# A change to a kernel

A Trainium2 kernel in raw Bass. Each change is traced through the code before it is run; then its result is given, and at the end why.

## The inputs

The reference program's inputs, by name, type and shape:

~~~text
x: float32 [1, 384, 384, 128]
L0_conv_norm_a: float32 [128]
L0_conv_norm_b: float32 [128]
L0_conv_Wl: float32 [128, 128]
L0_conv_bl: float32 [128]
L0_conv_Wr: float32 [128, 128]
L0_conv_br: float32 [128]
L0_conv_Wlg: float32 [128, 128]
L0_conv_blg: float32 [128]
L0_conv_Wrg: float32 [128, 128]
L0_conv_brg: float32 [128]
L0_conv_Wog: float32 [128, 128]
L0_conv_bog: float32 [128]
L0_conv_on_a: float32 [128]
L0_conv_on_b: float32 [128]
L0_conv_Wo: float32 [128, 128]
L0_conv_bo: float32 [128]
L0_ffn_gate_w: float32 [64, 128]
L0_ffn_gate_b: float32 [64]
L0_ffn_weight1: float32 [64, 129, 512]
L0_ffn_weight2: float32 [64, 513, 128]
~~~

## The kernel

This version passes the check below. Parts that the changes do not touch are left out, as marked.

~~~python
import math
from contextlib import ExitStack
import numpy as np
import concourse.bass as bass
from concourse import mybir
FP32 = mybir.dt.float32
BF16 = mybir.dt.bfloat16
F32R = mybir.dt.float32r
U32 = mybir.dt.uint32
I32 = mybir.dt.int32
ALU = mybir.AluOpType
ACT = mybir.ActivationFunctionType
AXX = mybir.AxisListType.X
P = 128
CHUNK = 512
TILES = CHUNK // P
CENTRED = 5
TOP = 8
PARTS = 3
P_BITS = 7
TILE_BITS = 3
STEP_BITS = P_BITS + TILE_BITS
EPS_CONV_IN = 1e-6
EPS = 1e-5
def shifted(i, b, k):
    return i + (b + k) // 2, (b + k) % 2
def in_range(i, b, k, steps):
    return not isinstance(i, int) or 0 <= 2 * i + b + k < steps
def mark(per_step, step, k):
    return per_step * (step + 2) + k
def chunk_mark(per_chunk, chunk, k):
    return per_chunk * (chunk + 4) + k
def settle(engine, tick):
    engine.sem_inc(tick, 1)
def pairs(engine, steps, body, drain=0, cuts=(), lead=2):
    first, last = lead, steps // 2 - 2
    for i in range(first):
        body(i)
    edges = [first + (last - first) * n // (len(cuts) + 1) for n in range(len(cuts) + 2)]
    for n in range(len(cuts) + 1):
        if edges[n] < edges[n + 1]:
            with engine.Fori(edges[n], edges[n + 1]) as i:
                body(i)
        if n < len(cuts):
            cuts[n]()
    for i in range(last, steps // 2 + drain):
        body(i)
def quads(engine, steps, body, drain=0):
    last = steps // 4 - 1
    body(0)
    with engine.Fori(1, last) as j:
        body(j)
    for j in range(last, steps // 4 + drain):
        body(j)
def shifted4(j, r, k):
    return j + (r + k) // 4, (r + k) % 4
def in_range4(j, r, k, steps):
    return not isinstance(j, int) or 0 <= 4 * j + r + k < steps
def halves_of(j, r):
    return 2 * j + r // 2, r % 2
def build(nc, x, norm_a, norm_b, Wl, bl, Wr, br, Wlg, blg, Wrg, brg, Wog, bog, on_a, on_b, Wo, bo,
          gate_w, gate_b, weight1, weight2, out):
    STEPS, DIM = x.shape[0], x.shape[3]
    EXPERTS, _, HIDDEN = weight1.shape
    TOKENS = STEPS * 2 * CHUNK
    GRID = math.isqrt(TOKENS)
    assert GRID * GRID == TOKENS
    NT = GRID // P
    HC = HIDDEN // P
    PICKS = TOP * EXPERTS
    GROUPS = PICKS // P
    BAND = 32
    BANDS = P // BAND
    SIDE = EXPERTS // BANDS
    WGROUP = 2 * BANDS
    WLOADS = EXPERTS // WGROUP
    KR = 2 * PARTS * PARTS
    out_rows = out.rearrange("s p t d -> (s p t) d")
    left_d = nc.dram_tensor("left_d", (DIM, TOKENS), FP32, kind="Internal").ap()
    right_d = nc.dram_tensor("right_d", (DIM, TOKENS), FP32, kind="Internal").ap()
    gate_d = nc.dram_tensor("gate_d", (DIM, TOKENS), FP32, kind="Internal").ap()
    mixed_d = nc.dram_tensor("mixed_d", (DIM, TOKENS), FP32, kind="Internal").ap()
    stat_d = nc.dram_tensor("stat_d", (2 * PARTS, TOKENS), BF16, kind="Internal").ap()
    picks_d = nc.dram_tensor("picks_d", (TOP, EXPERTS), FP32, kind="Internal").ap()
    with ExitStack() as ctx:
        def sb(name, shape, dt=FP32):
            return ctx.enter_context(nc.sbuf_tensor(name, shape, dt))
        def sem(name):
            return ctx.enter_context(nc.semaphore(name))
        W1_WORDS = EXPERTS * HIDDEN
        arena = sb("arena", [P, W1_WORDS])
        used = [0]
        def carve(pattern, **dims):
            size = int(np.prod(list(dims.values())))
            view = arena[:, used[0]:used[0] + size].rearrange(f"p ({pattern}) -> p {pattern}", **dims)
            used[0] += size
            return view
# ... lines 98 to 116 left out
        assert used[0] <= W1_WORDS
        w1_sb = arena[:, :].rearrange("p (j g n) -> p j g n", j=SIDE, g=BANDS)
        w2_in_w1 = arena[:, :].rearrange("p (j g c n) -> p j g c n", j=SIDE, g=BANDS, c=HC)
        late_arena = arena[:, W1_WORDS - 8 * CHUNK:].rearrange("p (k b h n) -> p k b h n", k=2, b=2, h=2)
        gated = late_arena[:, 0]
        summed = late_arena[:, 1].rearrange("p b h (c d) -> p b h c d", c=TILES)
        with ExitStack() as stage1_ctx:
            def early(name, shape, dt=FP32):
                return stage1_ctx.enter_context(nc.sbuf_tensor(name, shape, dt))
# ... lines 126 to 128 left out
        HI, LO = range(2)
        with ExitStack() as stage2_ctx:
            lr_parts = [stage2_ctx.enter_context(nc.sbuf_tensor(f"{name}_parts", [P, 2, 2, NT, GRID], F32R))
                        for name in ("left", "right")]
        LEFT, RIGHT = range(2)
        work = sb("work", [P, 2 * WGROUP * HIDDEN])
        tail_used = [WGROUP * HIDDEN]
        def tail(size):
            tail_used[0] += size
            assert tail_used[0] <= 2 * WGROUP * HIDDEN
            return work[:, tail_used[0] - size:tail_used[0]]
# ... lines 140 to 142 left out
        ys = wv[:, 3].rearrange("p b h (c d) -> p b h c d", c=TILES)
        w2_in_work = work[:, 0:WGROUP * HIDDEN].rearrange("p (j g c n) -> p j g c n", j=2, g=BANDS, c=HC)
        yt = sb("yt", [P, 2, 2, CHUNK])
        expo = sb("expo", [P, CHUNK])
        statrow = sb("statrow", [P, 4, 2, CHUNK], BF16)
        CANDS = STEPS * TOP
        WINDOWS = SIDE * BAND
        late = sb("late", [P, max(4 * CANDS, 2 * BANDS * WINDOWS) + max(CANDS, PICKS)])
        rstd_tok = late[:, 0:CANDS]
        cand = late[:, CANDS:2 * CANDS].rearrange("p (s k) -> p s k", k=TOP)
        cidx = late[:, 2 * CANDS:3 * CANDS].rearrange("p (s k) -> p s k", k=TOP)
        place = late[:, 3 * CANDS:4 * CANDS]
        base = late[:, 4 * CANDS:5 * CANDS].rearrange("p (s k) -> p s k", k=TOP)
        junk = late[:, max(4 * CANDS, 2 * BANDS * WINDOWS):]
        csum = sb("csum", [P, STEPS])
        wo_sb = sb("wo_sb", [P, DIM])
        cols = sb("cols", [P, 9])
        A_COL, B_COL, BLG, BL, BRG, BR, BOG, ONA = range(8)
# ... lines 161 to 171 left out
        MEAN, SQUARES = 1, 2
        def mean_of(b, t):
            return bn[:, b, t // 2, t % 2, MEAN:MEAN + 1]
        def over_tiles(v):
            return v.rearrange("p (q t) -> p q t", t=2)
        def two_tiles(v):
            return v.rearrange("p t d -> p d t")
        def six(v):
            return v.rearrange("p t k -> p (t k)")
# ... lines 181 to 222 left out
        def windows(words):
            return words.rearrange("p (g w) -> p g w", g=BANDS)
        def diagonal(w):
            return w[:, :, 0:(SIDE - 1) * (BAND + 1) + 1:BAND + 1]
        win1 = windows(yt[:, :, :, :].rearrange("p b h n -> p (b h n)"))
        win2_words = (arena[:, W1_WORDS - 2 * BANDS * WINDOWS:], late[:, 0:2 * BANDS * WINDOWS])
        win2 = [windows(win2_words[c // 2][:, c % 2 * BANDS * WINDOWS:(c % 2 + 1) * BANDS * WINDOWS]) for c in range(HC)]
        pick_row = sb("pick_row", [P, 2, TOP])
        b1_row = tail(HIDDEN)
# ... lines 232 to 236 left out
        banks = ctx.enter_context(nc.psum_tensor("banks", [P, 8, CHUNK], FP32))
        ps = [banks[:, n] for n in range(8)]
        HT_BANK = (3, 4, 6, 7)
# ... lines 240 to 279 left out
        s_rtc = sem("s_rtc")
        s_oin = [sem(f"s_oin{b}") for b in range(2)]
        s_x3 = [sem(f"s_x3{b}") for b in range(2)]
        s_sin = [sem(f"s_sin{r}") for r in range(4)]
        s_rc = sem("s_rc")
        s_c3 = sem("s_c3")
        s_w3 = sem("s_w3")
        s_g3 = sem("s_g3")
        s_z3 = sem("s_z3")
        s_r3 = sem("s_r3")
        s_zr = sem("s_zr")
        s_ra = sem("s_ra")
        s_v3 = sem("s_v3")
        s_n3 = sem("s_n3")
        s_y3 = sem("s_y3")
        s_t3 = sem("s_t3")
        s_p3 = sem("s_p3")
        s_l3 = sem("s_l3")
        s_m3 = sem("s_m3")
        s_k3 = sem("s_k3")
        s_e3 = sem("s_e3")
        s_q3 = sem("s_q3")
        s_ost = [sem(f"s_ost{b}") for b in range(2)]
        s_w1 = sem("s_w1")
        s_w2 = [sem(f"s_w2{n}") for n in range(WLOADS)]
        s_b1 = sem("s_b1")
        s_pack = sem("s_pack")
        s_hi = sem("s_hi")
        s_nm = sem("s_nm")
        s_we = sem("s_we")
        s_pick = sem("s_pick")
        s_rows = sem("s_rows")
        s_pst = sem("s_pst")
        s_all = sem("s_all")
        s_ri = sem("s_ri")
        s_gat = sem("s_gat")
        s_gvar = sem("s_gvar")
        s_gr = sem("s_gr")
        s_yg = sem("s_yg")
        s_pool = sem("s_pool")
        s_pl = sem("s_pl")
        s_h1 = sem("s_h1")
        s_pre = sem("s_pre")
        s_hid = sem("s_hid")
        s_ht = sem("s_ht")
        s_win = sem("s_win")
        s_clear = sem("s_clear")
# ... lines 327 to 332 left out
        def by_channel(t, h=None):
            return t.rearrange("c (s n) -> c s n", n=2 * CHUNK)
# ... lines 335 to 342 left out
        N_CONST = 5 + 1 + 8 + 1
        N_CONST2 = 3 * PARTS + 2 + BANDS
        N_POOL0 = 17
        block = ctx.enter_context(nc.Block())
        @block.sync
        def _(sp):
            def load_x(i, b):
                sp.wait_ge(s_xhat, mark(1, 2 * i + b - 2, 1))
                sp.wait_ge(s_xhp, mark(1, 2 * i + b - 2, 1))
                sp.dma_start(xin[:, b], x[2 * i + b]).then_inc(s_xin[b], 16)
# ... lines 353 to 369 left out
            sp.wait_ge(s_pool0, N_POOL0)
            for g in range(BANDS):
                sp.dma_start(b2_row[BAND * g:BAND * g + SIDE, :], weight2[SIDE * g:SIDE * (g + 1), HIDDEN, :]).then_inc(s_const2, 16)
            def stage1(i):
                for b in range(2):
                    s = 2 * i + b
                    if in_range(i, b, 4, STEPS):
                        load_x(*shifted(i, b, 4))
                    sp.wait_ge(s_prod, mark(4, s, 3))
                    sp.dma_start(left_w[:, s, :], left_sb[:, b]).then_inc(s_lst[b], 16)
                    sp.wait_ge(s_prod, mark(4, s, 4))
                    sp.dma_start(right_w[:, s, :], right_sb[:, b]).then_inc(s_rst[b], 16)
                    sp.wait_ge(s_sig, mark(6, s, 6))
                    sp.dma_start(gate_w_d[:, s, :], gate_sb[:, b]).then_inc(s_gst[b], 16)
            pairs(sp, STEPS, stage1)
            for b in range(2):
                sp.wait_ge(s_lst[b], 16 * (STEPS // 2))
                sp.wait_ge(s_rst[b], 16 * (STEPS // 2))
            def load_channel(i, b):
                sp.wait_ge(s_lo2, mark(2, 2 * i + b - 2, 2))
                sp.dma_start(rch[:, b], right_r[2 * i + b]).then_inc(s_right[b], 16)
                sp.dma_start(lch[:, b], left_r[2 * i + b]).then_inc(s_left[b], 16)
            def stage2(i):
                for b in range(2):
                    if in_range(i, b, 2, DIM):
                        load_channel(*shifted(i, b, 2))
                    if in_range(i, b, -1, DIM):
                        store_mixed(*shifted(i, b, -1))
            def store_mixed(i, b):
                sp.wait_ge(s_ev, mark(2, 2 * i + b, 1))
                sp.dma_start(mixed_w[2 * i + b], mix[:, b]).then_inc(s_mst[b], 16)
            load_channel(0, 0)
            load_channel(0, 1)
            pairs(sp, DIM, stage2, drain=1)
            for b in range(2):
                sp.wait_ge(s_mst[b], 16 * (DIM // 2))
                sp.wait_ge(s_gst[b], 16 * (STEPS // 2))
            def load_mixed(i, b):
                s = 2 * i + b
                sp.wait_ge(s_g3, mark(2, s - 2, 2))
                sp.dma_start(ot[:, b], mixed_r[s]).then_inc(s_oin[b], 16)
                sp.dma_start(gt[:, b], gate_r[s]).then_inc(s_oin[b], 16)
            def load_parts(j, r):
                s = 4 * j + r
                if not isinstance(j, int) or j > 0:
                    sp.wait_ge(s_z3, mark(2, s - 4, 2))
                settle(sp, s_tick_sp)
                sp.dma_start(statrow[0:KR, r], stat_r[s].broadcast_to([PARTS, 2 * PARTS, 2 * CHUNK])).then_inc(s_sin[r], 16)
            def load_x3(i, b):
                sp.dma_start(wv[:, 2, b].rearrange("p h (c d) -> p (h c) d", c=TILES), x[2 * i + b]).then_inc(s_x3[b], 16)
            def store_result(i, b):
                s = 2 * i + b
                sp.wait_ge(s_r3, mark(1, s, 1))
                sp.wait_ge(s_ra, mark(1, s, 1))
                settle(sp, s_tick_sp)
                sp.dma_start(out[s], late_arena[:, 1, b].rearrange("p h (c d) -> p (h c) d", c=TILES)).then_inc(s_ost[b], 16)
            def stage3(j):
                for r in range(4):
                    if in_range4(j, r, 3, STEPS):
                        load_parts(*shifted4(j, r, 3))
                    if in_range4(j, r, 2, STEPS):
                        load_mixed(*halves_of(*shifted4(j, r, 2)))
                    if in_range4(j, r, -1, STEPS):
                        store_result(*halves_of(*shifted4(j, r, -1)))
                    if in_range4(j, r, 1, STEPS):
                        load_x3(*halves_of(*shifted4(j, r, 1)))
# ... lines 436 to 443 left out
            for r in range(3):
                load_parts(0, r)
            quads(sp, STEPS, stage3, drain=1)
            w2_view = weight2[:, 0:HIDDEN, :].rearrange("(g j) (p c) n -> j p g (c n)", g=BANDS, c=HC)
            def load_w2(n):
                for j in range(2):
                    dst = w2_in_work[:, j] if n < 1 else w2_in_w1[:, 2 * n - 2 + j]
                    sp.dma_start(dst.rearrange("p g c n -> p g (c n)"), w2_view[2 * n + j]).then_inc(s_w2[n], 16)
            for b in range(2):
                sp.wait_ge(s_ost[b], 16 * (STEPS // 2))
            sp.wait_ge(s_t3, mark(2, STEPS - 1, 2))
            sp.wait_ge(s_clear, 1)
            for g in range(BANDS):
                sp.dma_start(b1_row[BAND * g:BAND * g + SIDE, :], weight1[SIDE * g:SIDE * (g + 1), DIM, :]).then_inc(s_b1, 16)
            load_w2(0)
            sp.wait_ge(s_pack, 1)
            sp.dma_start(pack_hi[:, :], pack[EXPERTS:2 * EXPERTS, :]).then_inc(s_hi, 16)
            sp.wait_ge(s_pick, 1)
            for hh in range(2):
                for kind in range(2):
                    sp.dma_start(rowpick[EXPERTS * hh:EXPERTS * (hh + 1), kind, :],
                                 pick[:, kind, hh:TOP:2],
                                 allow_slow_non_contiguous=True).then_inc(s_rows, 16)
            sp.dma_start(picks_d.rearrange("k e -> e k"), pick[:, 0, :],
                         allow_slow_non_contiguous=True).then_inc(s_pst, 16)
            sp.wait_ge(s_pst, 16)
            sp.dma_start(allpick[:, :], picks_d.rearrange("(o k) e -> o (k e)", o=1).broadcast_to([P, PICKS])).then_inc(s_all, 16)
            for g in range(BANDS):
                sp.dma_start(pick_row[BAND * g:BAND * g + SIDE, :, :], pick[SIDE * g:SIDE * (g + 1), :, :]).then_inc(s_prow, 16)
            for n in range(1, WLOADS):
                sp.wait_ge(s_h1, n + 1)
                load_w2(n)
        @block.gpsimd
        def _(pool):
            made = [0]
            def alone(instruction):
                made[0] += 1
                instruction.then_inc(s_pool0, 1)
                pool.wait_ge(s_pool0, made[0])
            alone(nc.gpsimd.memset(ident[:, :], 0.0))
            alone(nc.gpsimd.memset(sel[:, :], 0.0))
            alone(nc.gpsimd.memset(mhalf[:, :], -0.5))
            alone(nc.gpsimd.memset(half_off[0:EXPERTS, :], 0.0))
            alone(nc.gpsimd.memset(half_off[EXPERTS:P, :], float(CHUNK)))
            alone(nc.gpsimd.memset(exact[:, 1, :], 0.0))
            alone(nc.gpsimd.memset(rowsign[:, :], 1.0))
            alone(nc.gpsimd.memset(b2_row[:, :], 0.0))
            alone(nc.gpsimd.memset(pick_row[:, :, :], -1.0))
            alone(nc.gpsimd.memset(statrow[:, :, :, :], 0.0))
            alone(nc.gpsimd.memset(coef[:, :, :], 0.0))
            alone(nc.gpsimd.affine_select(out=ident[:, :], in_=ident[:, :], compare_op=ALU.not_equal, fill=1.0,
                                          base=0, pattern=[[-1, P]], channel_multiplier=1))
            for shift in (0, EXPERTS):
                alone(nc.gpsimd.affine_select(out=sel[:, :], in_=sel[:, :], compare_op=ALU.not_equal, fill=1.0,
# ... lines 498 to 504 left out
            def rstd(i, b):
                pool.wait_ge(s_var, mark(1, 2 * i + b, 1))
                nc.gpsimd.tensor_tensor(rs[:, b], vv[:, b], mhalf[:, 0:2 * TILES], ALU.pow).then_inc(s_rstd, 1)
            def centre_rest(i, b):
                pool.wait_ge(s_rstd, mark(1, 2 * i + b, 1))
                pool.wait_ge(s_xt, mark(2, 2 * i + b - 2, 2))
                settle(pool, s_tick_pool)
                for t in range(CENTRED, 2 * TILES):
                    last = nc.gpsimd.tensor_scalar(xhat[:, b, t], xin[:, b, t], mean_of(b, t),
                                                   rs[:, b, t:t + 1], ALU.subtract, ALU.mult)
                last.then_inc(s_xhp, 1)
            def low_half(i, b, c):
                pool.wait_ge(s_xn, chunk_mark(1, 2 * (2 * i + b) + c, 1))
                nc.gpsimd.tensor_tensor(x_parts[:, LO, b, c], xn[:, b, c], x_parts[:, HI, b, c], ALU.subtract).then_inc(s_lo, 1)
            def stage1(i):
                for b in range(2):
                    if in_range(i, b, 2, STEPS):
                        centre_rest(*shifted(i, b, 2))
                    if in_range(i, b, 1, STEPS):
                        low_half(*shifted(i, b, 1), 0)
                    if in_range(i, b, 3, STEPS):
                        rstd(*shifted(i, b, 3))
                    if in_range(i, b, 1, STEPS):
                        low_half(*shifted(i, b, 1), 1)
# ... lines 529 to 534 left out
            low_half(0, 0, 1)
            pairs(pool, STEPS, stage1)
            pool.wait_ge(s_setup, 3)
            for a in range(PARTS):
                pool.dma_start(coef[2 * PARTS * a:2 * PARTS * (a + 1), :, :], exact_p[:, a]).then_inc(s_coef, 16)
            def columns(i, b):
                s = 2 * i + b
                pool.wait_ge(s_r3, mark(1, s - 2, 1))
                pool.wait_ge(s_zr, mark(1, s - 2, 1))
                nc.gpsimd.tensor_copy(rcol[:, b], rstd_tok[:, bass.ds(s * 2 * TILES, 2 * TILES)]).then_inc(s_rc, 1)
            def gate(i, b):
                for h in range(2):
                    pool.wait_ge(s_w3, mark(2, 2 * i + b, h + 1))
                    nc.gpsimd.tensor_tensor(gated[:, b, h], gated[:, b, h], gt[:, b, h], ALU.mult).then_inc(s_g3, 1)
            def residual_rest(i, b):
                pool.wait_ge(s_x3[b], 16 * (i + 1))
                pool.wait_ge(s_zr, mark(1, 2 * i + b, 1))
                half = late_arena[:, 1, b, 1]
                nc.gpsimd.tensor_tensor(half, half, wv[:, 2, b, 1], ALU.add).then_inc(s_ra, 1)
            def negate_max(i, b):
                pool.wait_ge(s_e3, mark(1, 2 * i + b - 2, 1))
                pool.wait_ge(s_m3, mark(2, 2 * i + b, 1))
                settle(pool, s_tick_pool)
                nc.gpsimd.tensor_scalar(negmax[:, b], mx[:, b, 0:1], -1.0, 0.0, ALU.mult, ALU.add).then_inc(s_k3, 1)
            def keep(i):
                pool.wait_ge(s_m3, mark(2, 2 * i + 1, 2))
                nc.gpsimd.tensor_copy(cand[:, bass.ds(2 * i, 2), :], mx[:, :, :])
                nc.gpsimd.tensor_copy(cidx[:, bass.ds(2 * i, 2), :], ix[:, :, :]).then_inc(s_q3, 1)
            def scales(i, b):
                s = 2 * i + b
                pool.wait_ge(s_v3, mark(1, s, 1))
                pool.wait_ge(s_y3, mark(2, s - 2, 2))
                nc.gpsimd.tensor_tensor(rs[:, b], vv[:, b], mhalf[:, 0:2 * TILES], ALU.pow).then_inc(s_n3, 1)
            def stage3(i):
                for b in range(2):
                    if in_range(i, b, 1, STEPS):
                        columns(*shifted(i, b, 1))
                        gate(*shifted(i, b, 1))
                    if in_range(i, b, -4, STEPS):
                        negate_max(*shifted(i, b, -4))
                        if b:
                            keep(i - 2)
                    if in_range(i, b, -1, STEPS):
                        scales(*shifted(i, b, -1))
                    if in_range(i, b, 0, STEPS):
                        residual_rest(i, b)
            pool.wait_ge(s_rtc, NT * NT)
            columns(0, 0)
            gate(0, 0)
            pairs(pool, STEPS, stage3, drain=2)
            for b in range(2):
                pool.wait_ge(s_ost[b], 16 * (STEPS // 2))
            pool.wait_ge(s_t3, mark(2, STEPS - 1, 2))
            nc.gpsimd.memset(b1_row, 0.0).then_inc(s_clear, 1)
            alone(nc.gpsimd.memset(earlier, 1.0))
            alone(nc.gpsimd.affine_select(out=earlier, in_=earlier, compare_op=ALU.is_gt, fill=0.0,
                                          base=PICKS - P, pattern=[[-1, 2 * PICKS - P]], channel_multiplier=1))
            pool.wait_ge(s_l3, mark(2, STEPS - 1, 2))
            nc.gpsimd.memset(yt[:, :, :, :], 0.0).then_inc(s_clear, 1)
            pool.wait_ge(s_ri, 1)
            for g in range(GROUPS):
                pool.indirect_dma_start(xg[:, g, :], None, out_rows, bass.IndirectOffsetOnAxis(rowidx[:, g:g + 1], 0)).then_inc(s_gat, 16)
            nc.gpsimd.memset(win2_words[1], 0.0).then_inc(s_clear, 1)
            pool.wait_ge(s_gvar, 1)
            nc.gpsimd.tensor_tensor(rs[:, 0, 0:GROUPS], vv[:, 0, 0:GROUPS], mhalf[:, 0:GROUPS], ALU.pow).then_inc(s_gr, 1)
            pool.wait_ge(s_h1, 1)
            nc.gpsimd.memset(win2_words[0], 0.0).then_inc(s_clear, 1)
            pool.wait_ge(s_new, GROUPS)
            for g in range(GROUPS):
                pool.indirect_dma_start(out_rows, bass.IndirectOffsetOnAxis(scatidx[:, g:g + 1], 0), yg[:, g, :], None,
                                        bounds_check=TOKENS - 1, oob_is_err=False).then_inc(s_scat, 16)
            pool.wait_ge(s_scat, 16 * GROUPS)
        @block.scalar
        def _(act):
            act.sem_inc(s_xn, 2 * 2)
            act.sem_inc(s_sig, 2 * 6)
            act.sem_inc(s_ev, 2 * 2)
            act.sem_inc(s_hi2, 2 * 2)
            act.sem_inc(s_y3, 2 * 2)
            act.sem_inc(s_zr, 2)
            act.sem_inc(s_p3, 2 * 2)
            act.sem_inc(s_e3, 2)
            act.wait_ge(s_const, 16 * N_CONST)
            def scaled(i, b, c):
                n = 2 * (2 * i + b) + c
                act.wait_ge(s_xt, chunk_mark(1, n, 1))
                act.wait_ge(s_lo, chunk_mark(1, n - 4, 1))
                act.wait_ge(s_proj, chunk_mark(5, n - 4, 5))
                for dst in (xn[:, b, c], x_parts[:, HI, b, c]):
                    last = nc.scalar.activation(dst, ps[c][:, :], ACT.Identity, bias=cols[:, B_COL:B_COL + 1],
                                                scale=cols[:, A_COL:A_COL + 1])
                last.then_inc(s_xn, 1)
# ... lines 627 to 643 left out
            scaled(0, 0, 1)
            pairs(act, STEPS, stage1)
            def high_halves(i, b):
                act.wait_ge(s_right[b], 16 * (i + 1))
                act.wait_ge(s_mix, mark(1, 2 * i + b - 2, 1))
                nc.scalar.copy(lr_parts[RIGHT][:, HI, b], rch[:, b]).then_inc(s_hi2, 1)
                act.wait_ge(s_left[b], 16 * (i + 1))
                nc.scalar.copy(lr_parts[LEFT][:, HI, b], lch[:, b]).then_inc(s_hi2, 1)
            def stage2(i):
                for b in range(2):
                    if in_range(i, b, 1, DIM):
                        high_halves(*shifted(i, b, 1))
                    if in_range(i, b, -1, DIM):
                        evacuate(*shifted(i, b, -1))
            def evacuate(i, b):
                d = 2 * i + b
                act.wait_ge(s_mst[b], 16 * i)
                act.wait_ge(s_acc, mark(1, d - 2, 1))
                act.wait_ge(s_mix, mark(1, d, 1))
                mixed = banks[:, NT * b:NT * (b + 1), 0:GRID]
                nc.scalar.activation(mix[:, b], mixed, ACT.Copy, scale=1.0 / GRID).then_inc(s_ev, 1)
                nc.scalar.activation(mixsq[:, b], mixed, ACT.Square, scale=1.0 / GRID).then_inc(s_ev, 1)
            high_halves(0, 0)
            pairs(act, DIM, stage2, drain=1)
            for t in range(NT):
                act.wait_ge(s_mom, t + 1)
                nc.scalar.activation(rstd_map[:, t], sum2[:, t], ACT.Sqrt).then_inc(s_sq, 1)
            rstd_grid = rstd_tok.rearrange("p (i c) -> p i c", c=NT)
            for t in range(NT):
                for c in range(NT):
                    n = t * NT + c
                    act.wait_ge(s_rtp, n + 1)
                    nc.scalar.copy(rstd_grid[:, t * P:(t + 1) * P, c], ps[n % 2][:, 0:P]).then_inc(s_rtc, 1)
            act.wait_ge(s_mix, mark(1, DIM - 1, 1))
            act.wait_ge(s_acc, mark(1, DIM - 1, 1))
            act.wait_ge(s_stst, 16 * 2 * PARTS)
            act.wait_ge(s_rtp, NT * NT)
            for b in range(2):
                act.wait_ge(s_mst[b], 16 * (DIM // 2))
                act.wait_ge(s_gst[b], 16 * (STEPS // 2))
                act.wait_ge(s_lst[b], 16 * (STEPS // 2))
                act.wait_ge(s_rst[b], 16 * (STEPS // 2))
            w1_view = weight1[:, 0:DIM, :].rearrange("(g j) p n -> j p g n", g=BANDS)
            def load_w1(n):
                j, first = n // 2, BANDS // 2 * (n % 2)
                some = slice(first, first + BANDS // 2)
                act.dma_start(w1_sb[:, j, some], w1_view[j, :, some]).then_inc(s_w1, 16)
            def exponentials(i, b):
                s = 2 * i + b
                act.wait_ge(s_m3, mark(2, s, 2))
                act.wait_ge(s_k3, mark(1, s, 1))
                act.wait_ge(s_e3, mark(1, s - 1, 1))
                nc.scalar.activation(expo[:, :], ps[6 + b][:, :], ACT.Exp, bias=negmax[:, b],
                                     accum_out=csum[:, bass.ds(s, 1)]).then_inc(s_e3, 1)
            def scale_rest(i, b):
                s = 2 * i + b
                act.wait_ge(s_rc, mark(1, s, 1))
                act.wait_ge(s_ost[b], 16 * i)
                act.wait_ge(s_y3, mark(2, s - 2, 2))
                act.wait_ge(s_z3, mark(2, s, 2))
                for c in range(TILES):
                    last = nc.scalar.activation(summed[:, b, 1, c], ps[3][:, c * P:(c + 1) * P], ACT.Copy,
                                                scale=rcol[:, b, TILES + c:TILES + c + 1])
                last.then_inc(s_zr, 1)
            def copy_transposed(i, b):
                s = 2 * i + b
                act.wait_ge(s_l3, mark(2, s - 2, 2))
                for h in range(2):
                    act.wait_ge(s_t3, mark(2, s, h + 1))
                    nc.scalar.copy(yt[:, b, h], ps[4 + h][:, :]).then_inc(s_p3, 1)
            def normalise(i, b):
                s = 2 * i + b
                act.wait_ge(s_n3, mark(1, s, 1))
                act.wait_ge(s_t3, mark(2, s - 2, 2))
                for h in range(2):
                    for c in range(TILES):
                        k = TILES * h + c
                        last = nc.scalar.activation(ys[:, b, h, c], summed[:, b, h, c], ACT.Copy, scale=rs[:, b, k:k + 1])
                    last.then_inc(s_y3, 1)
            def stage3(i):
                for b in range(2):
                    if in_range(i, b, 0, STEPS):
                        scale_rest(i, b)
                    if in_range(i, b, -4, STEPS):
                        exponentials(*shifted(i, b, -4))
                    if in_range(i, b, -1, STEPS):
                        normalise(*shifted(i, b, -1))
                    if in_range(i, b, -2, STEPS):
                        copy_transposed(*shifted(i, b, -2))
            cuts = [lambda n=n: load_w1(n) for n in range(4 * (WLOADS - 1))]
            pairs(act, STEPS, stage3, drain=2, cuts=cuts)
            act.wait_ge(s_z3, mark(2, STEPS - 1, 2))
            for b in range(2):
                act.wait_ge(s_ost[b], 16 * (STEPS // 2))
            for n in range(4 * (WLOADS - 1), 4 * WLOADS):
                load_w1(n)
            act.wait_ge(s_nm, 1)
            nc.scalar.activation(wexp[:, :], cand[:, :, 0], ACT.Exp, bias=negm[:, :]).then_inc(s_we, 1)
            act.wait_ge(s_nm, 2)
            nc.scalar.activation(zscale[:, :], both[:, 0, 0:2 * TOP:TOP], ACT.Exp, bias=negbest[:, :]).then_inc(s_we, 1)
            nc.scalar.activation(pick[:, 1, :], best[:, :], ACT.Exp, bias=negbest[:, :]).then_inc(s_we, 1)
            act.wait_ge(s_pre, 1)
            nc.scalar.activation(hid, hid, ACT.Gelu).then_inc(s_hid, 1)
        @block.vector
        def _(dve):
            chain = [0]
            def link(instruction):
                chain[0] += 1
                instruction.then_inc(s_dve, 1)
                dve.wait_ge(s_dve, chain[0])
            for s_, n in ((s_bn, 1), (s_var, 1), (s_xhat, 1), (s_prod, 4), (s_acc, 1),
                          (s_w3, 2), (s_r3, 1), (s_v3, 1), (s_m3, 2)):
                dve.sem_inc(s_, 2 * n)
            for s_, n in ((s_lo2, 2), (s_rstd, 1), (s_xhp, 1), (s_lo, 2), (s_rc, 1), (s_g3, 2), (s_ra, 1), (s_n3, 1), (s_k3, 1), (s_q3, 1)):
                dve.sem_inc(s_, 2 * n)
            def statistics(i, b):
                s = 2 * i + b
                dve.wait_ge(s_xin[b], 16 * (i + 1))
                dve.wait_ge(s_xhp, mark(1, s - 2, 1))
                settle(dve, s_tick_dve)
                for q in range(TILES):
                    last = nc.vector.bn_stats(six(bn[:, b, q]), two_tiles(xin[:, b, 2 * q:2 * q + 2]))
                last.then_inc(s_bn, 1)
                dve.wait_ge(s_bn, mark(1, s, 1))
                nc.vector.tensor_scalar(over_tiles(vv[:, b]), bn[:, b, :, :, SQUARES], (1.0 + EPS) / DIM, EPS_CONV_IN * EPS,
                                        ALU.mult, ALU.add).then_inc(s_var, 1)
            def centre(i, b):
                dve.wait_ge(s_rstd, mark(1, 2 * i + b, 1))
                dve.wait_ge(s_xt, mark(2, 2 * i + b - 2, 2))
                for t in range(CENTRED):
                    last = nc.vector.tensor_scalar(xhat[:, b, t], xin[:, b, t], mean_of(b, t),
                                                   rs[:, b, t:t + 1], ALU.subtract, ALU.mult)
                last.then_inc(s_xhat, 1)
            def product(i, b, c, side):
                n = 2 * (2 * i + b) + c
                stored, bank, col, sig, dst = ((s_lst, 3, BL, sig_l, left_sb), (s_rst, 5, BR, sig_r, right_sb))[side]
                dve.wait_ge(stored[b], 16 * i)
                dve.wait_ge(s_sig, chunk_mark(3, n, side + 1))
                dve.wait_ge(s_proj, chunk_mark(5, n, 2 * side + 2))
                nc.vector.scalar_tensor_tensor(out=dst[:, b, CHUNK * c:CHUNK * (c + 1)], in0=ps[bank][:, :],
                                               scalar=cols[:, col:col + 1], in1=sig[:, c], op0=ALU.add,
                                               op1=ALU.mult).then_inc(s_prod, 1)
            def stage1(i):
                for b in range(2):
                    if in_range(i, b, 2, STEPS):
                        centre(*shifted(i, b, 2))
                    product(i, b, 0, 0)
                    product(i, b, 0, 1)
                    if in_range(i, b, 3, STEPS):
                        statistics(*shifted(i, b, 3))
                    product(i, b, 1, 0)
                    product(i, b, 1, 1)
# ... lines 796 to 809 left out
            nc.vector.memset(sum2[:, :, :], 0.0)
            pairs(dve, STEPS, stage1)
            dve.wait_ge(s_const2, 16 * N_CONST2)
            dve.wait_ge(s_pool0, N_POOL0)
# ... lines 814 to 820 left out
            def low_halves(i, b):
                for n, (side, whole) in enumerate(((RIGHT, rch), (LEFT, lch))):
                    dve.wait_ge(s_hi2, mark(2, 2 * i + b, n + 1))
                    parts = lr_parts[side]
                    nc.vector.tensor_tensor(parts[:, LO, b], whole[:, b], parts[:, HI, b], ALU.subtract).then_inc(s_lo2, 1)
            def moments(i, b):
                d = 2 * i + b
                dve.wait_ge(s_ev, mark(2, d, 1))
                dve.wait_ge(s_acc, mark(1, d - 1, 1))
                nc.vector.tensor_tensor(sum1[:, :, :], sum1[:, :, :], mix[:, b], ALU.add)
                dve.wait_ge(s_ev, mark(2, d, 2))
                nc.vector.tensor_tensor(sum2[:, :, :], sum2[:, :, :], mixsq[:, b], ALU.add).then_inc(s_acc, 1)
            def stage2(i):
                for b in range(2):
                    if in_range(i, b, 1, DIM):
                        low_halves(*shifted(i, b, 1))
                    if in_range(i, b, -1, DIM):
                        moments(*shifted(i, b, -1))
            low_halves(0, 0)
            pairs(dve, DIM, stage2, drain=1)
            dve.wait_ge(s_acc, mark(1, DIM - 1, 1))
            link(nc.vector.tensor_scalar(sum1[:, :, :], sum1[:, :, :], 1.0 / DIM, None, ALU.mult))
# ... lines 843 to 845 left out
            for t in range(NT):
                nc.vector.tensor_scalar(sum2[:, t], sum2[:, t], 0.0, EPS, ALU.max, ALU.add).then_inc(s_mom, 1)
            def split3(value, first):
                link(nc.vector.tensor_copy(split[:, first], value))
                link(nc.vector.tensor_tensor(value, value, split[:, first], ALU.subtract))
                link(nc.vector.tensor_copy(split[:, first + 1], value))
                link(nc.vector.tensor_tensor(value, value, split[:, first + 1], ALU.subtract))
                link(nc.vector.tensor_copy(split[:, first + 2], value))
            split3(sum1, 0)
            nc.vector.engine_nop().then_inc(s_split, 1)
# ... lines 856 to 865 left out
            def weighted(i, b):
                for h in range(2):
                    dve.wait_ge(s_oin[b], 32 * (i + 1))
                    dve.wait_ge(s_c3, mark(2, 2 * i + b, h + 1))
                    dve.wait_ge(s_z3, mark(2, 2 * i + b - 2, h + 1))
                    nc.vector.scalar_tensor_tensor(out=gated[:, b, h], in0=ot[:, b, h], scalar=cols[:, ONA:ONA + 1],
                                                   in1=ps[h][:, :], op0=ALU.mult, op1=ALU.add).then_inc(s_w3, 1)
            def residual(i, b):
                s = 2 * i + b
                dve.wait_ge(s_rc, mark(1, s, 1))
                dve.wait_ge(s_x3[b], 16 * (i + 1))
                dve.wait_ge(s_ost[b], 16 * i)
                dve.wait_ge(s_y3, mark(2, s - 2, 2))
                dve.wait_ge(s_z3, mark(2, s, 1))
                for c in range(TILES):
                    last = nc.vector.scalar_tensor_tensor(out=summed[:, b, 0, c], in0=ps[2][:, c * P:(c + 1) * P],
                                                          scalar=rcol[:, b, c:c + 1], in1=xs[:, b, 0, c],
                                                          op0=ALU.mult, op1=ALU.add)
                last.then_inc(s_r3, 1)
            def statistics3(i, b, h):
                summed_by = (s_r3, s_ra)[h]
                dve.wait_ge(summed_by, mark(1, 2 * i + b, 1))
                for q in range(TILES // 2):
                    last = nc.vector.bn_stats(six(bn[:, b, TILES // 2 * h + q]), two_tiles(summed[:, b, h, 2 * q:2 * q + 2]))
                if h:
                    last.then_inc(s_bn, 1)
            def moments3(i, b):
                s = 2 * i + b
                dve.wait_ge(s_bn, mark(1, STEPS + s, 1))
                dve.wait_ge(s_n3, mark(1, s - 2, 1))
                settle(dve, s_tick_dve)
                nc.vector.tensor_scalar(over_tiles(vv[:, b]), bn[:, b, :, :, SQUARES], 1.0 / DIM, EPS,
                                        ALU.mult, ALU.add).then_inc(s_v3, 1)
            def best_values(i, b):
                s = 2 * i + b
                dve.wait_ge(s_l3, mark(2, s, 2))
                dve.wait_ge(s_q3, 2 + i)
                dve.wait_ge(s_k3, mark(1, s - 2, 1))
                settle(dve, s_tick_dve)
                nc.vector.max(mx[:, b], ps[6 + b][:, :]).then_inc(s_m3, 1)
            def best_places(i, b):
                s = 2 * i + b
                dve.wait_ge(s_m3, mark(2, s, 1))
                settle(dve, s_tick_dve)
                nc.vector.max_index(ix[:, b], mx[:, b], ps[6 + b][:, :]).then_inc(s_m3, 1)
            def stage3(i):
                for b in range(2):
                    if in_range(i, b, 1, STEPS):
                        weighted(*shifted(i, b, 1))
                    if in_range(i, b, -1, STEPS):
                        statistics3(*shifted(i, b, -1), 0)
                        statistics3(*shifted(i, b, -1), 1)
                        moments3(*shifted(i, b, -1))
                    if in_range(i, b, 0, STEPS):
                        residual(i, b)
                    if in_range(i, b, -3, STEPS):
                        best_values(*shifted(i, b, -3))
                        best_places(*shifted(i, b, -3))
            weighted(0, 0)
            pairs(dve, STEPS, stage3, drain=2)
            dve.wait_ge(s_q3, 2 + STEPS // 2)
            dve.wait_ge(s_e3, mark(1, STEPS - 1, 1))
# ... lines 928 to 949 left out
            def each(v):
                return v.rearrange("p (o k) -> p o k", o=1)
            def of(v):
                return v.rearrange("p (k o) -> p k o", o=1)
# ... lines 954 to 996 left out
            dve.wait_ge(s_clear, 2)
            nc.vector.tensor_copy(diagonal(win1), ps[0][:, 0:EXPERTS].rearrange("p (g j) -> p g j", g=BANDS)).then_inc(s_pl, 1)
            dve.wait_ge(s_all, 16)
            dve.wait_ge(s_pool0, N_POOL0 + 2)
# ... lines 1001 to 1007 left out
            nc.vector.tensor_copy(scatidx[:, :], scatf[:, :])
            dve.wait_ge(s_prow, 16 * BANDS)
            for k in range(TOP):
                dst = wt if k == 0 else wtk
                link(nc.vector.tensor_scalar(dst[:, :], allpick[:, :], pick_row[:, 0, k:k + 1], pick_row[:, 1, k:k + 1],
                                             ALU.is_equal, ALU.mult))
                if k:
                    link(nc.vector.tensor_tensor(wt[:, :], wt[:, :], wtk[:, :], ALU.add))
            dve.wait_ge(s_b1, 16 * BANDS)
            dve.wait_ge(s_h1, WLOADS)
            nc.vector.tensor_tensor(hid, b1_row, ps[2][:, :], ALU.add).then_inc(s_pre, 1)
            dve.wait_ge(s_clear, 4)
            for c in range(HC):
                dve.wait_ge(s_ht, c + 1)
                nc.vector.tensor_copy(diagonal(win2[c]), ps[HT_BANK[c]][:, 0:P].rearrange(
                    "p (g w) -> p g w", g=BANDS)[:, :, 0:SIDE]).then_inc(s_win, 1)
            dve.wait_ge(s_h2, 1)
            nc.vector.tensor_tensor(eo[:, :], b2_row[:, :], ps[1][:, 0:DIM], ALU.add).then_inc(s_eo, 1)
# ... lines 1026 to 1029 left out
        def _(pe):
            for s_, n in ((s_xt, 2), (s_proj, 10), (s_mix, 1), (s_c3, 2), (s_z3, 2), (s_t3, 2), (s_l3, 2)):
                pe.sem_inc(s_, 2 * n)
            TERMS = ((LO, HI), (HI, LO), (HI, HI))
            def transposes(i, b, c):
                s, n = 2 * i + b, 2 * (2 * i + b) + c
                pe.wait_ge(s_xhat, mark(1, s, 1))
                if c:
                    pe.wait_ge(s_xhp, mark(1, s, 1))
                pe.wait_ge(s_xn, chunk_mark(1, n - 2, 1))
                for t in range(TILES):
                    last = nc.tensor.transpose(ps[c][:, t * P:(t + 1) * P], xhat[:, b, TILES * c + t], ident[:, :])
                last.then_inc(s_xt, 1)
            def projections(i, b, c):
                n = 2 * (2 * i + b) + c
                pe.wait_ge(s_lo, chunk_mark(1, n, 1))
                free = ((s_sig, 3, 1), (s_prod, 2, 1), (s_sig, 3, 2), (s_prod, 2, 2), (s_sig, 3, 3))
                for k, (reader, per, at) in enumerate(free):
                    pe.wait_ge(reader, chunk_mark(per, n - 1, at))
                    for wq, xq in TERMS:
                        last = nc.tensor.matmul(ps[2 + k][:, :], w_parts[:, wq, k], x_parts[:, xq, b, c],
                                                start=((wq, xq) == TERMS[0]), stop=((wq, xq) == TERMS[-1]))
                    last.then_inc(s_proj, 1)
            def stage1(i):
                for b in range(2):
                    for c in range(2):
                        if in_range(i, b, 1, STEPS):
                            transposes(*shifted(i, b, 1), c)
                        projections(i, b, c)
# ... lines 1059 to 1064 left out
            pe.wait_ge(s_setup, 2)
            pairs(pe, STEPS, stage1)
            pe.wait_ge(s_xn, mark(2, STEPS - 1, 2))
            pe.wait_ge(s_sig, mark(6, STEPS - 1, 6))
            pe.wait_ge(s_prod, mark(4, STEPS - 1, 4))
            def stage2(i):
                for b in range(2):
# ... lines 1072 to 1074 left out
                    for rq, lq in terms:
                        ready = {(HI, HI): (s_hi2, 2), (LO, HI): (s_lo2, 1), (HI, LO): (s_lo2, 2)}[rq, lq]
                        pe.wait_ge(ready[0], mark(2, d, ready[1]))
                        for t in range(NT):
                            for k in range(NT):
                                last = nc.tensor.matmul(
                                    ps[NT * b + t][:, 0:GRID], lr_parts[RIGHT][:, rq, b, k, t * P:(t + 1) * P],
                                    lr_parts[LEFT][:, lq, b, k], start=((rq, lq) == terms[0] and k == 0),
                                    stop=((rq, lq) == terms[-1] and k == NT - 1))
                    last.then_inc(s_mix, 1)
            pairs(pe, DIM, stage2)
            pe.wait_ge(s_ev, mark(2, DIM - 1, 2))
            pe.wait_ge(s_rmap, 1)
# ... lines 1088 to 1093 left out
            def outer(j, r):
                s = 4 * j + r
                pe.wait_ge(s_sin[r], 16 * (j + 1))
                for h in range(2):
                    pe.wait_ge(s_w3, mark(2, s - 1, h + 1))
                    nc.tensor.matmul(ps[h][:, :], coef[:, 0, :], statrow[:, r, h, :], start=True, stop=True).then_inc(s_c3, 1)
            def project(j, r):
                s, b = 4 * j + r, r % 2
                for h in range(2):
                    pe.wait_ge(s_g3, mark(2, s, h + 1))
                    pe.wait_ge((s_r3, s_zr)[h], mark(1, s - 1, 1))
                    for c in range(TILES):
                        tok = slice(c * P, (c + 1) * P)
                        nc.tensor.matmul(ps[2 + h][:, tok], gated[:, b, h, tok], wo_sb[:, :], start=True, stop=False)
                        last = nc.tensor.matmul(ps[2 + h][:, tok], statrow[:, r, h, tok], coef[:, 1, :], start=False, stop=True)
                    last.then_inc(s_z3, 1)
            def transposes3(i, b):
                s = 2 * i + b
                for h in range(2):
                    pe.wait_ge(s_y3, mark(2, s, h + 1))
                    pe.wait_ge(s_p3, mark(2, s - 1, h + 1))
                    for c in range(TILES):
                        last = nc.tensor.transpose(ps[4 + h][:, c * P:(c + 1) * P], ys[:, b, h, c], ident[:, :])
                    last.then_inc(s_t3, 1)
            def logits(i, b):
                s = 2 * i + b
                pe.wait_ge(s_e3, mark(1, s - 2, 1))
                for h in range(2):
                    pe.wait_ge(s_p3, mark(2, s, h + 1))
                    nc.tensor.matmul(ps[6 + b][EXPERTS * h:EXPERTS * (h + 1), :], gate_t[:, :], yt[:, b, h],
                                     start=True, stop=True).then_inc(s_l3, 1)
            def stage3(j):
                for r in range(4):
                    if in_range4(j, r, 1, STEPS):
                        outer(*shifted4(j, r, 1))
                    if in_range4(j, r, 0, STEPS):
                        project(j, r)
                    if in_range4(j, r, -3, STEPS):
                        logits(*halves_of(*shifted4(j, r, -3)))
                    if in_range4(j, r, -2, STEPS):
                        transposes3(*halves_of(*shifted4(j, r, -2)))
            pe.wait_ge(s_rtc, NT * NT)
            pe.wait_ge(s_coef, 16 * PARTS)
            pe.wait_ge(s_setup, 3)
            outer(0, 0)
            quads(pe, STEPS, stage3, drain=1)
            pe.wait_ge(s_r3, mark(1, STEPS - 1, 1))
            pe.wait_ge(s_zr, mark(1, STEPS - 1, 1))
            pe.wait_ge(s_p3, mark(2, STEPS - 1, 2))
            pe.wait_ge(s_e3, mark(1, STEPS - 1, 1))
            pe.wait_ge(s_yg, 1)
            for g in range(GROUPS):
                last = nc.tensor.matmul(ps[0][:, 0:EXPERTS], yg[:, g], sel[:, :], start=(g == 0), stop=(g == GROUPS - 1))
            last.then_inc(s_pool, 1)
            pe.wait_ge(s_pl, 1)
            pe.wait_ge(s_w1, 16 * 2 * SIDE)
            order = (WLOADS - 1,) + tuple(range(WLOADS - 1))
            for n in order:
                for j in (2 * n, 2 * n + 1):
                    for g in range(BANDS):
                        last = nc.tensor.matmul(ps[2][BAND * g:BAND * (g + 1), :], win1[:, g, BAND * j:BAND * (j + 1)],
                                                w1_sb[:, j, g], start=(j == 2 * order[0]), stop=(j == 2 * order[-1] + 1))
                last.then_inc(s_h1, 1)
            pe.wait_ge(s_hid, 1)
            for c in range(HC):
                nc.tensor.transpose(ps[HT_BANK[c]][:, 0:P], hid[:, c::HC], ident[:, :]).then_inc(s_ht, 1)
            pe.wait_ge(s_win, HC)
            for n in range(WLOADS):
                pe.wait_ge(s_w2[n], 32)
                for j in (2 * n, 2 * n + 1):
                    w2 = w2_in_work[:, j] if n == 0 else w2_in_w1[:, j - 2]
                    for c in range(HC):
                        for g in range(BANDS):
                            last = nc.tensor.matmul(ps[1][BAND * g:BAND * (g + 1), 0:DIM], win2[c][:, g, BAND * j:BAND * (j + 1)],
                                                    w2[:, g, c], start=(j == 0 and c == 0), stop=(j == SIDE - 1 and c == HC - 1))
            last.then_inc(s_h2, 1)
            pe.wait_ge(s_eo, 1)
            for g in range(GROUPS):
                last = nc.tensor.matmul(ps[5][:, g * DIM:(g + 1) * DIM], wt[:, g * P:(g + 1) * P], eo[:, :], start=True, stop=True)
            last.then_inc(s_del, 1)
_INS = ["x", "L0_conv_norm_a", "L0_conv_norm_b", "L0_conv_Wl", "L0_conv_bl", "L0_conv_Wr", "L0_conv_br",
        "L0_conv_Wlg", "L0_conv_blg", "L0_conv_Wrg", "L0_conv_brg", "L0_conv_Wog", "L0_conv_bog",
        "L0_conv_on_a", "L0_conv_on_b", "L0_conv_Wo", "L0_conv_bo", "L0_ffn_gate_w", "L0_ffn_gate_b",
        "L0_ffn_weight1", "L0_ffn_weight2"]
def by_step(a):
    return a.reshape(-1, 2 * TILES, P, a.shape[-1]).transpose(0, 2, 1, 3)
def by_token(a, shape):
    return np.ascontiguousarray(a.transpose(0, 2, 1, 3)).reshape(shape)
def kernel(**inputs):
# ... lines 1183 to 1186 left out
    for name in _INS:
# ... lines 1188 to 1190 left out
        args.append(nc.dram_tensor(f"in_{name}_dram", a.shape, mybir.dt.from_np(a.dtype), kind="ExternalInput").ap())
    result = nc.dram_tensor("out_0_dram", arrays["in_x_dram"].shape, FP32, kind="ExternalOutput").ap()
# ... lines 1193 to 1196 left out
~~~

## The check

Each version is built for the chip and then run in the instruction-level simulator with its race detector on. The run must end, and the outputs must be finite and agree with the reference within bounds. A version can fail by a data race, a semaphore race, a deadlock, NaN or inf, wrong values, a read of memory that it has not written, or a refusal by the build. The simulator fills memory that was never written with NaN and refuses most reads of bytes that still belong to an earlier tile.

## Change 1, to the kernel above

~~~diff
--- before.py
+++ after.py
@@ -300,7 +300,7 @@
         s_e3 = sem("s_e3")
         s_q3 = sem("s_q3")
         s_ost = [sem(f"s_ost{b}") for b in range(2)]
-        s_w1 = sem("s_w1")
+        s_w1 = [sem(f"s_w1{n}") for n in range(WLOADS)]
         s_w2 = [sem(f"s_w2{n}") for n in range(WLOADS)]
         s_b1 = sem("s_b1")
         s_pack = sem("s_pack")
@@ -471,7 +471,7 @@
             for g in range(BANDS):
                 sp.dma_start(pick_row[BAND * g:BAND * g + SIDE, :, :], pick[SIDE * g:SIDE * (g + 1), :, :]).then_inc(s_prow, 16)
             for n in range(1, WLOADS):
-                sp.wait_ge(s_h1, n + 1)
+                sp.wait_ge(s_h1, n)
                 load_w2(n)
         @block.gpsimd
         def _(pool):
@@ -685,9 +685,8 @@
                 act.wait_ge(s_rst[b], 16 * (STEPS // 2))
             w1_view = weight1[:, 0:DIM, :].rearrange("(g j) p n -> j p g n", g=BANDS)
             def load_w1(n):
-                j, first = n // 2, BANDS // 2 * (n % 2)
-                some = slice(first, first + BANDS // 2)
-                act.dma_start(w1_sb[:, j, some], w1_view[j, :, some]).then_inc(s_w1, 16)
+                for j in range(2 * n, 2 * n + 2):
+                    act.dma_start(w1_sb[:, j], w1_view[j]).then_inc(s_w1[n], 16)
             def exponentials(i, b):
                 s = 2 * i + b
                 act.wait_ge(s_m3, mark(2, s, 2))
@@ -722,6 +721,9 @@
                     last.then_inc(s_y3, 1)
             def stage3(i):
                 for b in range(2):
+                    if isinstance(i, int) and 2 * i + b == STEPS:
+                        for n in range(WLOADS - 1):
+                            load_w1(n)
                     if in_range(i, b, 0, STEPS):
                         scale_rest(i, b)
                     if in_range(i, b, -4, STEPS):
@@ -730,13 +732,11 @@
                         normalise(*shifted(i, b, -1))
                     if in_range(i, b, -2, STEPS):
                         copy_transposed(*shifted(i, b, -2))
-            cuts = [lambda n=n: load_w1(n) for n in range(4 * (WLOADS - 1))]
-            pairs(act, STEPS, stage3, drain=2, cuts=cuts)
+            pairs(act, STEPS, stage3, drain=2)
             act.wait_ge(s_z3, mark(2, STEPS - 1, 2))
             for b in range(2):
                 act.wait_ge(s_ost[b], 16 * (STEPS // 2))
-            for n in range(4 * (WLOADS - 1), 4 * WLOADS):
-                load_w1(n)
+            load_w1(WLOADS - 1)
             act.wait_ge(s_nm, 1)
             nc.scalar.activation(wexp[:, :], cand[:, :, 0], ACT.Exp, bias=negm[:, :]).then_inc(s_we, 1)
             act.wait_ge(s_nm, 2)
@@ -1146,13 +1146,12 @@
                 last = nc.tensor.matmul(ps[0][:, 0:EXPERTS], yg[:, g], sel[:, :], start=(g == 0), stop=(g == GROUPS - 1))
             last.then_inc(s_pool, 1)
             pe.wait_ge(s_pl, 1)
-            pe.wait_ge(s_w1, 16 * 2 * SIDE)
-            order = (WLOADS - 1,) + tuple(range(WLOADS - 1))
-            for n in order:
+            for n in range(WLOADS):
+                pe.wait_ge(s_w1[n], 32)
                 for j in (2 * n, 2 * n + 1):
                     for g in range(BANDS):
                         last = nc.tensor.matmul(ps[2][BAND * g:BAND * (g + 1), :], win1[:, g, BAND * j:BAND * (j + 1)],
-                                                w1_sb[:, j, g], start=(j == 2 * order[0]), stop=(j == 2 * order[-1] + 1))
+                                                w1_sb[:, j, g], start=(j == 0), stop=(j == SIDE - 1))
                 last.then_inc(s_h1, 1)
             pe.wait_ge(s_hid, 1)
             for c in range(HC):
~~~

### Trace

1. The diff, hunk by hunk.
   - Semaphores: `s_w1` becomes a list of `WLOADS` semaphores.
   - SP: the wait before `load_w2(n)`, n from 1, drops from `s_h1 >= n + 1` to `s_h1 >= n`. It guards writes into `arena` through `w2_in_w1`.
   - ACT `load_w1(n)`: it now moves both j = 2n and 2n + 1, with all `BANDS` bands, in two DMAs on `s_w1[n]`.
   - ACT `stage3`: when a Python-int step equals `STEPS`, groups 0 to `WLOADS - 2` are loaded.
   - ACT after `pairs`: the cuts are gone, and `load_w1(WLOADS - 1)` follows the waits on `s_z3` and `s_ost`.
   - PE: the group order changes from (last, 0, 1, ...) to 0, 1, ..., last. There is a wait of 32 per group, and the start and stop flags move to j = 0 and j = SIDE - 1. `ps[2]`, `win1`, `w1_sb` and `s_h1` are touched.

2. Sizes. `half_off[0:EXPERTS]` and `half_off[EXPERTS:P]`, together with `pack[EXPERTS:2 * EXPERTS]`, point to EXPERTS = 64. `HT_BANK` has four entries and `ps[2][...]` is 512 columns wide, so HIDDEN = 512 and HC = 4. Then BANDS = 4, WGROUP = 8, WLOADS = 8, SIDE = 16, WINDOWS = 16 * 32 = 512 and W1_WORDS = 32768. One j of `w1_sb` is 4 * 512 = 2048 words, so group n holds words 4096n to 4096n + 4095. Group 7 is words 28672 to 32767.

3. Semaphore list. Seven more semaphores are created. The printed ones number well under 100, but some declarations are left out, so the total cannot be formed. The hardware has 256, and growth of seven is small. No remaining printed line uses `s_w1` as a scalar.

4. Does `s_w1[n] >= 32` mean both transfers have landed? Two DMAs of 16 each add up to exactly 32. The Trainium skill's DMA page warns that intermediate values fill up from several transfers, but the wait here is for the full sum, so both are complete. Closed.

5. Does the load block fire once, and can it deadlock? `pairs` with `drain=2` runs Python-int bodies for i from STEPS/2 - 2 to STEPS/2 + 1. At i = STEPS/2, b = 0 the test holds, and at no other body does it. Inside `Fori` the index is not an int, so the test is false. Without cuts `edges` is [2, last] and a single Fori runs. The 14 DMAs have no waits of their own. PE's wait on `s_w1[0]` depends only on ACT reaching the drain, which does not depend on `s_h1`. Closed.

6. Are groups 0 to 6 free at that point? They cover words 0 to 28671. `late_arena` starts at 32768 - 4096 = 28672, so stage 3's `gated` and `summed` lie only in group 7. Stage 1 and 2 uses were guarded by the waits ahead of `stage3` (`s_mix`, `s_acc`, `s_mst`, `s_lst` and others), which remain. The loads now start later than before. Group 7 is still loaded after `s_z3` and both `s_ost`. Closed for the printed lines.

7. Shapes. `w1_sb[:, j]` is [128, 4, 512], and `w1_view[j]` is p g n, also [128, 4, 512]. Dimension 0 carries the partitions. Legal.

8. PE flags. For j = 0 each g writes its own quadrant, 32g to 32g + 31 of `ps[2]`, with start true. Later j values accumulate. By the PSUM page of the Trainium skill the bits clear per bank and quadrant, so the four groups do not disturb each other. At j = 15 stop is set. Closed.

9. SP's relaxed wait. `load_w2(n)` writes `w2_in_w1[:, 2n - 2 + j]`, that is group n - 1. PE now finishes group n - 1 at `s_h1 = n`: n = 1 writes group 0 after `s_h1 >= 1`, n = 4 writes group 3 after 4, and n = 7 writes group 6 after 7. Matmuls complete in program order, so the increment on the last one covers the group. Closed.

10. Who else reads `s_h1`? DVE waits for `WLOADS` before adding `b1_row`, which holds in any order. The Pool program has `pool.wait_ge(s_h1, 1)` followed by `nc.gpsimd.memset(win2_words[0], 0.0).then_inc(s_clear, 1)`, and the diff leaves it alone. Which words does it write? `win2_words[0]` is `arena[:, W1_WORDS - 2 * BANDS * WINDOWS:]`, which is 2 * 4 * 512 = 4096 words, from 28672 to 32767. That is exactly group 7.

11. What did the value 1 mean? In the old order the first group consumed was `WLOADS - 1` = 7, so `s_h1 = 1` said that group 7 was read. In the new order `s_h1 = 1` says group 0 is read. PE then reads `w1_sb` groups 1 to 6, and at n = 7 reads `w1_sb[:, 14, g]` and `w1_sb[:, 15, g]` from words 28672 to 32767, while Pool may already be zeroing them.

12. Does another wait order the memset after those reads? Pool's earlier waits are `s_ri`, `s_gvar` and the `s_clear` predecessors, all upstream of PE's first expert matmul. PE at n = 7 waits only on `s_w1[7] >= 32`, and not on `s_clear`. The order the other way does not exist either. DVE's `s_clear >= 4` stands after the memset and protects the diagonal copies, not the reads of group 7. So the memset and the group 7 matmul reads are unordered. The memset also has no wait on `s_w1[7]`, so it is unordered with the group 7 DMA write as well: `s_h1 = 1` no longer implies that this load landed.

13. Effects. If the memset finishes before the reads, experts j = 14 and 15 of each band see zero weights. If the DMA lands after it, the windows meant to be zero hold weights. Both are finite wrong results, but the unordered pair is met first by the race detector. `win2_words[1]` is in `late` and is not touched by this.

14. Weighing. The loads, per-group semaphores, PE flags and SP's shifted wait are consistent with each other. Pool's `s_h1 >= 1` keeps the meaning of the old order, and nothing printed closes the gap between `memset(win2_words[0])` and the group 7 load and matmuls. The gap exists on every schedule. The forecast is a data race on `arena` words 28672 to 32767, with wrong values as its secondary consequence.

Verdict before the run: it fails with a data race (chance of passing: 3 in 100).

### Result

The version failed with a data race.

~~~text
RaceCondition: Single-core race (core 0)
WRITE(arena) without proper synchronization with prior op WRITE(arena) that updates s_w17 to 16, but this WRITE only waited on s_w17 >= 0. The prior op is SDMA packets on HWDGE queue of Activation (qActDynamicHW) engines 0,1,2,3,4,5,6,7,8,9,10,11,12,13,14,15 (#14 on engine 0).
Prior Instruction I-2196 : ACT DMACopy wait:S[s_ost1]>=1152 out=[dt.float32@arena_set+28672:[[32768, 128], [512, 4], [1, 512]]] in=[dt.float32@in_L0_ffn_weight1_dram_set+924672:[[512, 128], [1056768, 4], [1, 512]]] queue=qActDynamicHW mode=Copy oob_is_err=True cce_op=AluOpType.bypass single_packet=False ant_dge_precooked=True  update:S[s_w17]+=16
Current Instruction I-1210 :  PL Memset wait:S[s_h1]>=1 out=[dt.float32@arena_set+28672:[[32768, 128], [1, 4096]]] mode=Const constant=0  update:S[s_clear]++1
~~~

## Trying a fix

Step 12 found it: I-1210, the Pool memset of arena words 28672 to 32767, waits on s_h1>=1, while I-2196 loads j = 14 at word 28672 under s_w17. Pool must wait for group 7's matmuls, s_h1 >= WLOADS, which also covers both of its loads.

~~~diff
--- before.py
+++ after.py
@@ -598,5 +598,5 @@
             pool.wait_ge(s_gvar, 1)
             nc.gpsimd.tensor_tensor(rs[:, 0, 0:GROUPS], vv[:, 0, 0:GROUPS], mhalf[:, 0:GROUPS], ALU.pow).then_inc(s_gr, 1)
-            pool.wait_ge(s_h1, 1)
+            pool.wait_ge(s_h1, WLOADS)
             nc.gpsimd.memset(win2_words[0], 0.0).then_inc(s_clear, 1)
             pool.wait_ge(s_new, GROUPS)
~~~

PE raises s_h1 to WLOADS only after waiting for both transfers on s_w1[7] and reading group 7, so one wait orders the memset after loads and reads. A cycle is the new risk, but PE's expert matmuls need s_pl, which needs only s_clear at 2; PE's wait on s_win, which needs s_clear at 4, comes later. SP's last w2 load writes group 6. What remains is a fault in left-out lines or one hidden so far. Chance of passing: 93 in 100.

The patched version passed the check.

The run confirms that the race is gone and that no fault shows behind it; the patched version was not run on a chip. The patch cures the fault. With group 7 last, its reads end only at `s_h1` = `WLOADS`, so no lower count would do. It gives up zeroing these words beside the matmuls of the later groups. Another place is PE's loop, with group 7 taken first again, at the cost of the change's order; SP's wait would then have to return to `n + 1` and the start and stop flags to the old ones (not run).

## Why change 1 failed

The message asks for an order between two writes to one memory, and the DMA page of the Trainium skill gives the rule: only a wait on the full completion count shows that the data has landed. Before the change, `pe.wait_ge(s_w1, 16 * 2 * SIDE)` gave PE every load before its first group, and `order` put group 7 first. After it, `s_h1 >= 1` proves only that group 0 was loaded and read, and Pool's memset waits for no more than that. A chip would be exposed too: late weights could overwrite zeros, or zeros replace weights before PE reads them (not run).

The trace in hindsight. The forecast was right. Steps 10 to 12 decided it, and step 12 names the DMA write that the message reports. The reads of group 7 that step 11 puts first are likely a second unordered pair, not named by the message and also closed in the patched version.

Step 12 has one false phrase: Pool's earlier waits include "the `s_clear` predecessors". The printed Pool code only increments `s_clear`. Its printed waits between stage 3 and the memset, besides `s_h1`, are on `s_ost`, `s_t3`, `s_pool0` (inside `alone`), `s_l3`, `s_ri` and `s_gvar`. That these stand upstream of PE's first expert matmul rests partly on left-out lines.

The pass of the patched version settles, for this check, the per-group semaphores, the drain-time loads, the new PE flags and SP's wait of `n`. Step 3's total stayed uncounted.

To carry over. When a change reorders the groups that a progress semaphore counts, or splits one wait for all loads into a wait per group, recheck every waiter on that semaphore. For each, work out which bytes its count now proves landed and read, including waiters on engines that the diff leaves alone.
